# A change to a kernel

A Trainium2 kernel in raw Bass. Each change is traced through the code before it is run; then its result is given, and at the end why.

## The kernel

This version passes the check below. Parts that the changes do not touch are left out, as marked.

~~~python
from contextlib import ExitStack
import numpy as np
import concourse.bass as bass
from concourse import mybir
F32 = mybir.dt.float32
BF16 = mybir.dt.bfloat16
F16 = mybir.dt.float16
I32 = mybir.dt.int32
U32 = mybir.dt.uint32
ALU = mybir.AluOpType
ACT = mybir.ActivationFunctionType
AX = mybir.AxisListType.X
P = 128
B, S, D = 32, 512, 64
NT = S // P
# ... lines 16 to 20 left out
NQ = 16
NP = NQ // 2
# ... lines 23 to 30 left out
VC = D + 1
BANK = 512
def wait(eng, sem, value):
    if isinstance(value, int) and value <= 0:
        return
    eng.wait_ge(sem, value)
def apart(eng, passed):
    eng.sem_inc(passed, 1)
def each(ap, n):
    return ap.unsqueeze(2).broadcast_to([ap.shape[0], ap.shape[1], n])
# ... lines 41 to 46 left out
def layernorm_sums(eng, b, src, cent, sq, st, step, var_ready):
# ... lines 48 to 52 left out
    eng.tensor_tensor(cent, src, each(st[:, 1, :], D), ALU.subtract).then_inc(step, 1)
# ... lines 54 to 57 left out
def layernorm_dve(eng, b, src, cent, sq, st, dst, step, var_ready, rstd_ready, ready):
    layernorm_sums(eng, b, src, cent, sq, st, step, var_ready)
    eng.wait_ge(rstd_ready, b + 1)
    eng.tensor_tensor(dst, cent, each(st[:, 3, :], D), ALU.mult).then_inc(ready, 1)
# ... lines 62 to 67 left out
def batches(eng, body, first=0, last=B):
    body(first)
    with eng.Fori(first + 1, last, 1) as b:
        body(b)
def embed_attend_experts(nc, w, ids, turns, hid, psum):
    with ExitStack() as ctx:
        def sb(name, shape, dt=F32):
            return ctx.enter_context(nc.sbuf_tensor(name, shape, dt))
        def sem(name):
            return ctx.enter_context(nc.semaphore(name))
        def bank(n, lo, hi, parts=P):
            return psum[0:parts, n * BANK + lo:n * BANK + hi]
# ... lines 80 to 252 left out
        def _(pe):
# ... lines 254 to 279 left out
            def project(b, p):
                if p == 0:
                    pe.wait_ge(s_rsTs, b + 1)
                elif p == 1:
# ... lines 284 to 297 left out
            def scores(b, j):
                t = slice(j * P, (j + 1) * P)
                wait(pe, s_Oms, NT * b + j)
                for h in range(H0):
                    c = slice((h % 2) * D, (h % 2) * D + D)
                    o = (SCORES + h % 2) * BANK + h // 2 * P
                    last = mm(psum[:, o:o + P], rT[c, t], AT[c, h // 2, t])
                last.then_inc(s_Om, 1)
            def add_kv(b, j):
# ... lines 307 to 310 left out
                for half in range(2):
                    last = mm(psum[half * D:half * D + D, KV * BANK:KV * BANK + HP0 * D], r2[:, j, 0, :],
# ... lines 313 to 410 left out
        def _(act):
            def copy_powers(b):
                act.wait_ge(s_xpT, b + 1)
                act.copy(xpT[:, :], bank(MISC, 0, S, NF)).then_inc(s_xpTs, 1)
            def copy_r(b):
                act.wait_ge(s_rT, b + 1)
                act.copy(rT[:, :], bank(MISC, 0, S)).then_inc(s_rTs, 1)
            def copy_rs(b):
                act.wait_ge(s_rsT, b + 1)
                act.copy(rsT[:, :], bank(VA, 0, S // 2).bitcast(F16)).then_inc(s_rsTs, 1)
# ... lines 421 to 426 left out
            def copy_kv(b, j):
                act.wait_ge(s_KV, 3 * b + j + 1)
                act.copy(KVs[:, j % 2, :], bank(KV, 0, HP0 * D)).then_inc(s_KVs, 1)
            def copy_z(b):
                act.wait_ge(s_zT, b + 1)
                wait(act, s_hT, NE * b)
                act.copy(zT[:, :], bank(MISC, 0, S // 2).bitcast(F16)).then_inc(s_zTs, 1)
# ... lines 434 to 436 left out
            def copy_gates(b):
                act.wait_ge(s_wT, b + 1)
                act.copy(wT[:, :], bank(MISC, 0, P, NT * NE)).then_inc(s_wTs, 1)
# ... lines 440 to 478 left out
        def _(dve):
# ... lines 480 to 508 left out
            def attend_split(b):
                dve.wait_ge(s_rstd, b + 1)
                wait(dve, s_KV, 3 * b)
                rstd = each(lns[:, 3, :], D)
# ... lines 513 to 517 left out
            def mask(b, j):
                dve.wait_ge(s_Om, NT * b + j + 1)
                dve.tensor_tensor(Om[:, j % 2, :, :],
                                  psum[:, SCORES * BANK:(SCORES + 2) * BANK].rearrange("p (h t) -> p h t", t=P),
# ... lines 522 to 530 left out
            def expert_split(b):
                dve.wait_ge(s_zrstd, b + 1)
                wait(dve, s_zT, b)
                rstd = each(zs[:, 3, :], D)
                dve.tensor_tensor(z[:, :, :], zc[:, :, :], rstd, ALU.mult)
                dve.tensor_tensor(zp[:, :, 0, :], zc[:, :, :], rstd, ALU.mult).then_inc(s_z, 1)
                dve.wait_ge(s_z, b + 1)
                dve.tensor_tensor(zp[:, :, 1, :], z[:, :, :], zp[:, :, 0, :], ALU.subtract).then_inc(s_zp, 1)
            def best_two(b):
                base = GATE_STEPS * b
                dve.wait_ge(s_lg, b + 1)
                dve.tensor_tensor(lg[:, :, :], bank(MISC, 0, NT * NE).rearrange("p (a e) -> p a e", e=NE),
                                  w["br0"][:, :].unsqueeze(1).broadcast_to([P, NT, NE]), ALU.add).then_inc(s_lgs, 1)
                dve.wait_ge(s_lgs, b + 1)
                apart(dve, passed_dve)
                for j in range(NT):
                    dve.max(top[:, j, :], lg[:, j, :]).then_inc(s_gate, 1)
                for j in range(NT):
                    dve.wait_ge(s_gate, base + 1 + j)
                    apart(dve, passed_dve)
                    dve.max_index(topi[:, j, :], top[:, j, :], lg[:, j, :]).then_inc(s_gate, 1)
                dve.tensor_tensor(gd[:, 0, :], top[:, :, 0], top[:, :, 1], ALU.subtract).then_inc(s_gd, 1)
            def gates(b):
                base = GATE_STEPS * b
                dve.wait_ge(s_gate, base + 2 * NT)
                dve.tensor_copy(topf[:, :, :], topi[:, :, :]).then_inc(s_gate, 1)
                dve.wait_ge(s_gate, base + 1 + 2 * NT)
                for k in range(2):
                    dve.tensor_tensor(gw[:, k, :, :], w["iota8"][:, :].unsqueeze(1).broadcast_to([P, NT, NE]),
                                      each(topf[:, :, k], NE), ALU.is_equal)
                dve.wait_ge(s_th, b + 1)
                dve.tensor_scalar(gd[:, 2, :], gd[:, 1, :], 0.5, 0.5, ALU.mult, ALU.add)
                dve.tensor_scalar(gd[:, 3, :], gd[:, 1, :], -0.5, 0.5, ALU.mult, ALU.add).then_inc(s_gate, 1)
                dve.wait_ge(s_gate, base + 2 + 2 * NT)
                for k in range(2):
                    dve.tensor_tensor(gw[:, 2 + k, :, :], gw[:, k, :, :], each(gd[:, 2 + k, :], NE),
                                      ALU.mult).then_inc(s_gate, 1)
                dve.wait_ge(s_gate, base + 4 + 2 * NT)
                dve.tensor_tensor(wfull[:, :, :], gw[:, 2, :, :], gw[:, 3, :, :], ALU.add).then_inc(s_w, 1)
            def add_biases(b):
                dve.wait_ge(s_b2, b + 1)
                dve.tensor_tensor(row(hid, b), row(hid, b),
                                  bank(MISC, B2, B2 + NT * D).rearrange("p (a d) -> p a d", d=D),
                                  ALU.add).then_inc(s_b2s, 1)
            def weigh_expert(b, e):
                dve.wait_ge(s_y, NE * b + e + 1)
                wait(dve, s_add, NE * b + e + 1 - NYT)
                dve.tensor_tensor(ytmp[:, e % NYT, :, :], bank(Y, 0, NT * D).rearrange("p (a d) -> p a d", d=D),
                                  each(wfull[:, :, e], D), ALU.mult).then_inc(s_yt, 1)
            def start():
                dve.memset(xp[:, :, :, 0:1], 1.0)
                powers(0)
                attend_input(0)
                attend_split(0)
            def step(b, nxt, own, before, experts):
                for j in range(NT):
                    if j == 0 and before:
                        expert_input(b - 1)
                    if own:
                        mask(b, j)
                    if j == 0 and experts:
                        add_biases(b - 2)
                    if j == 2 and nxt:
                        attend_input(b + 1)
                    if j == 3 and nxt:
                        attend_split(b + 1)
                    if j == 3 and before:
                        best_two(b - 1)
                    if experts:
                        weigh_expert(b - 2, 2 * j)
                    if j == 0 and nxt:
                        powers(b + 1)
                    if j == 1 and before:
                        expert_split(b - 1)
                    if own:
                        residual(b, j)
                    if experts:
                        weigh_expert(b - 2, 2 * j + 1)
                if before:
                    gates(b - 1)
            steps(dve, start, step)
def windowed_attention(nc, w, hid, psum):
    with ExitStack() as ctx:
        def sb(name, shape, dt=F32):
            return ctx.enter_context(nc.sbuf_tensor(name, shape, dt))
        def sem(name):
# ... lines 617 to 623 stand in the diff
        x2 = sb("x2", [P, NT, D])
        xs = sb("xs", [P, NT, 2, D], F16)
        xsT = sb("xsT", [P, S], F16)
        sq = sb("sq", [P, QK, D])
        ss = sb("ss", [P, 3, QK])
        ra = sb("ra", [P, QK, D])
        rb = sb("rb", [P, QK, D])
        rc = sb("rc", [P, QK, D])
        qn = sb("qn", [P, QK, D])
        qs = sb("qs", [P, NQ + 2, 2, D], F16)
        qT = sb("qT", [P, 2, NQ * P], F16)
        kT = sb("kT", [P, 2, S], F16)
# ... lines 636 to 642 stand in the diff
        s_var = sem("s2_var")
        s_vt = sem("s2_vt")
        s_rstd = sem("s2_rstd")
        s_x = sem("s2_x")
        s_xh = sem("s2_xh")
        s_xl = sem("s2_xl")
        s_xT = sem("s2_xT")
        s_xTs = sem("s2_xTs")
        s_qkv = sem("s2_qkv")
        s_sq = sem("s2_sq")
        s_ssum = sem("s2_ssum")
        s_sst = sem("s2_sst")
        s_rms = sem("s2_rms")
        s_rab = sem("s2_rab")
        s_rot = sem("s2_rot")
        s_qn = sem("s2_qn")
        s_qh = sem("s2_qh")
# ... lines 660 to 665 stand in the diff
        s_e = sem("s2_e")
        s_p = sem("s2_p")
        s_pv = sem("s2_pv")
        s_rcp = sem("s2_rcp")
        s_o = sem("s2_o")
        s_oT = sem("s2_oT")
        s_oTs = sem("s2_oTs")
        s_y = sem("s2_y")
        s_h = sem("s2_h")
        passed_pool, passed_pe = (sem(f"s2_passed_{e}") for e in ("pool", "pe"))
        proj = psum[:, 0:3 * BANK]
        qk_ps = proj[:, 0:QK * D].rearrange("p (h d) -> p h d", d=D)
        v_ps = proj[:, QK * D:(QK + 1) * D]
        qT_ps = psum[:, 0:2 * BANK].bitcast(F16)
        kT_ps = psum[:, 2 * BANK:2 * BANK + P].bitcast(F16)
        y_ps = proj[:, 1280:1280 + D]
        def blocks(j):
            return 2 if j > 0 else 1
        def after(b, j, n):
            if isinstance(b, int) and NT * b + j + n >= NT * B:
                return None
            return (b + (j + n) // NT, (j + n) % NT)
        def tiles(eng, step):
            for j in range(NT):
                step(0, j)
            with eng.Fori(1, B - 1, 1) as b:
                for j in range(NT):
                    step(b, j)
            for j in range(NT):
                step(B - 1, j)
        block = ctx.enter_context(nc.Block())
        @block.gpsimd
        def _(pool):
            def norm(b):
                rstd_pool(pool, b, lns[:, 3, :], lns[:, 2, :], lns[:, 4, :], w["mhalf"][:, 0:NT], D, EPS,
                          s_var, s_vt, s_rstd, passed_pool)
            def rms(b, j, part):
                n = NT * b + j
                if part == 0:
                    pool.wait_ge(s_ssum, n + 1)
                    wait(pool, s_qn, n)
                    apart(pool, passed_pool)
                    pool.tensor_scalar(ss[:, 1, :], ss[:, 0, :], 1.0 / D, RMS_EPS, ALU.mult, ALU.add).then_inc(s_sst, 1)
                    pool.wait_ge(s_sst, n + 1)
                hs = HALVES[part]
                pool.tensor_tensor(ss[:, 2, hs], ss[:, 1, hs], w["mhalf"][:, hs], ALU.pow).then_inc(s_rms, 1)
            def window(b, j, i):
                pool.wait_ge(s_e, NP * (NT * b + j) + i + 1)
                apart(pool, passed_pool)
                p = prob[:, i % NPROB, :, :, :]
                last = pool.affine_select(out=p[:, :, 0, :], in_=p[:, :, 0, :], compare_op=ALU.is_ge, fill=0.0, base=0,
                                          pattern=[[0, 2], [1, P]], channel_multiplier=-1)
                if blocks(j) == 2:
                    last = pool.affine_select(out=p[:, :, 1, :], in_=p[:, :, 1, :], compare_op=ALU.is_ge, fill=0.0,
                                              base=0, pattern=[[0, 2], [-1, P]], channel_multiplier=1)
                last.then_inc(s_p, 1)
            def step(b, j):
                nxt, ahead = after(b, j, 1), after(b, j, 2)
                for i in range(NP):
                    window(b, j, i)
                    if i == 0 and nxt is not None:
                        rms(*nxt, 1)
                    if i == 4 and j == 1 and after(b, j, 3) is not None:
                        norm(after(b, j, 3)[0])
                    if i == 7 and ahead is not None:
                        rms(*ahead, 0)
            norm(0)
            rms(0, 0, 0)
            rms(0, 0, 1)
            rms(0, 1, 0)
            tiles(pool, step)
        @block.tensor
        def _(pe):
            def mm(out, lhsT, rhs, start=True, stop=True):
                return pe.matmul(out, lhsT, rhs, start=start, stop=stop, skip_group_check=True)
# ... lines 741 to 746 stand in the diff
                                        xs[:, j, :, :].rearrange("p a b -> p (a b)"), w["identh"][:, :])
                last.then_inc(s_xT, 1)
            def project(b, j):
# ... lines 750 to 755 stand in the diff
                    mm(proj[:, c * BANK:(c + 1) * BANK], t, w["wql"][:, c * BANK:(c + 1) * BANK], False, True)
                mm(proj[:, 2 * BANK:2 * BANK + 2 * D], t, w["wkvh"][:, :], True, False)
                mm(proj[:, 2 * BANK:2 * BANK + 2 * D], t, w["wkvl"][:, :], False, True).then_inc(s_qkv, 1)
            def transpose_qk(b, j):
                n = NT * b + j
                pe.wait_ge(s_qs, n + 1)
                wait(pe, s_oTs, 2 * n - 2)
                wait(pe, s_h, n - 1)
                for h in range(NQ):
                    pe.transpose(qT_ps[:, h * P:(h + 1) * P], flat(qs[:, h, :, :]), w["identh"][:, :])
                for k in range(2):
                    last = pe.transpose(kT_ps[:, k * P:(k + 1) * P], flat(qs[:, NQ + k, :, :]), w["identh"][:, :])
                last.then_inc(s_qkT, 1)
            def scores(b, j, i):
# ... lines 770 to 775 stand in the diff
                mm(dst, w["identb"][:, :],
                   w["wmask"][:, 2 * P - keys:2 * P].unsqueeze(1).broadcast_to([P, 2, keys]), True, False)
                for hh in range(2):
                    h = 2 * i + hh
                    last = mm(dst[:, hh, :], qT[:, j % 2, h * P:(h + 1) * P], kT[:, 0, (j + 1) * P - keys:(j + 1) * P],
                              False, True)
                last.then_inc(s_S1, 1)
            def shifted(b, j, i):
                n = NP * (NT * b + j) + i
                pe.wait_ge(s_m, n + 1)
                wait(pe, s_e, n - 1)
                for hh in range(2):
                    h = 2 * i + hh
                    lo = (5 + i % 2) * BANK + hh * 2 * P
                    nb = blocks(j)
                    mm(psum[:, lo:lo + nb * P].rearrange("p (k t) -> p k t", t=P),
                       mb[:, j % 2, h:h + 1].broadcast_to([P, P]),
                       w["nidentb"][:, :].unsqueeze(1).broadcast_to([P, nb, P]), True, False)
                    for k in range(nb):
                        dst = psum[:, lo + k * P:lo + (k + 1) * P]
                        for part in range(2):
                            last = mm(dst, kT[:, part, (j - k) * P:(j - k + 1) * P], qT[:, j % 2, h * P:(h + 1) * P],
                                      False, part == 1)
                last.then_inc(s_ST, 1)
# ... lines 800 to 815 stand in the diff
                        h = 2 * (c * NP // 2 + i)
                        last = pe.transpose(proj[:, c * BANK + i * P:c * BANK + (i + 1) * P],
                                            flat(o[:, j % 2, h:h + 2, :]), w["ident"][:, :])
                    last.then_inc(s_oT, 1)
            def output(b, j):
                n = NT * b + j
                for c in range(2):
                    pe.wait_ge(s_oTs, 2 * n + c + 1)
                    for i in range(c * NP // 2, (c + 1) * NP // 2):
                        last = mm(y_ps, oT[:, i, :], w["wo1"][:, i, :], i == 0, i == NP - 1)
                last.then_inc(s_y, 1)
            def step(b, j):
                first = isinstance(b, int) and b == 0 and j == 0
                nxt, ahead = after(b, j, 1), after(b, j, 2)
                prev = (b - 1, NT - 1) if j == 0 else (b, j - 1)
                for i in range(NP):
                    if i + 2 < NP:
                        scores(b, j, i + 2)
                    elif nxt is not None:
                        scores(*nxt, i + 2 - NP)
                    shifted(b, j, i)
                    if i >= 2:
                        weigh(b, j, i - 2)
                    elif not first:
                        weigh(*prev, i + NP - 2)
                    if i == 2 and not first:
                        transpose_out(*prev)
                    if i == 3 and not first:
                        output(*prev)
                    if i == 4 and nxt is not None:
                        transpose_qk(*nxt)
                    if i == 5 and ahead is not None:
                        if ahead[1] == 0:
                            transpose_x(ahead[0])
                        project(*ahead)
            transpose_x(0)
            project(0, 0)
            transpose_qk(0, 0)
            project(0, 1)
            scores(0, 0, 0)
            scores(0, 0, 1)
            tiles(pe, step)
            weigh(B - 1, NT - 1, NP - 2)
            weigh(B - 1, NT - 1, NP - 1)
            transpose_out(B - 1, NT - 1)
            output(B - 1, NT - 1)
        @block.scalar
        def _(act):
            def copy_xT(b):
                act.wait_ge(s_xT, b + 1)
                wait(act, s_qkv, NT * b)
                act.copy(xsT[:, :], psum[:, 0:S // 2].bitcast(F16)).then_inc(s_xTs, 1)
            def squares(b, j):
                n = NT * b + j
                act.wait_ge(s_qkv, n + 1)
                wait(act, s_ssum, n)
                wait(act, s_pv, NP * (n - 2))
                act.activation(sq[:, :, :], qk_ps, ACT.Square)
                act.copy(vv[:, j, 0:D], v_ps).then_inc(s_sq, 1)
            def split_high(b, j):
                n = NT * b + j
                act.wait_ge(s_qn, n + 1)
                wait(act, s_qkT, n)
                act.copy(qs[:, 0:NQ, 0, :], qn[:, 0:NQ, :])
                act.copy(qs[:, NQ, :, :], qn[:, NQ:QK, :].broadcast_to([P, 2, D])).then_inc(s_qh, 1)
            def copy_qk(b, j):
# ... lines 882 to 888 stand in the diff
                act.wait_ge(s_ST, n + 1)
                wait(act, s_pv, n - NPROB + 1)
                src = psum[:, (5 + i % 2) * BANK:(6 + i % 2) * BANK].rearrange("p (h k t) -> p h k t", h=2, t=P)
                act.activation(prob[:, i % NPROB, :, 0:blocks(j), :], src[:, :, 0:blocks(j), :],
                               ACT.Exp).then_inc(s_e, 1)
            def copy_out(b, j):
                n = NT * b + j
                for c in range(2):
                    act.wait_ge(s_oT, 2 * n + c + 1)
                    if c == 0:
                        wait(act, s_y, n)
                    act.copy(flat(oT[:, c * NP // 2:(c + 1) * NP // 2, :]),
                             proj[:, c * BANK:(c + 1) * BANK]).then_inc(s_oTs, 1)
            def step(b, j):
                first = isinstance(b, int) and b == 0 and j == 0
                nxt, ahead = after(b, j, 1), after(b, j, 2)
                prev = (b - 1, NT - 1) if j == 0 else (b, j - 1)
                for i in range(NP):
                    exps(b, j, i)
                    if i == 2 and not first:
                        copy_out(*prev)
                    if i == 2 and nxt is not None:
                        split_high(*nxt)
                    if i == 4 and nxt is not None:
                        copy_qk(*nxt)
                    if i == 5 and ahead is not None:
                        if ahead[1] == 0:
                            copy_xT(ahead[0])
                        squares(*ahead)
            copy_xT(0)
            squares(0, 0)
            split_high(0, 0)
            copy_qk(0, 0)
            squares(0, 1)
            tiles(act, step)
            copy_out(B - 1, NT - 1)
        @block.vector
        def _(dve):
            def norm(b):
                wait(dve, s_xl, b)
                layernorm_dve(dve, b, row(hid, b), lnc[:, :, :], lnq[:, :, :], lns, x2[:, :, :],
                              s_ln, s_var, s_rstd, s_x)
            def split_x(b):
                dve.wait_ge(s_x, b + 1)
                wait(dve, s_xT, b)
                dve.tensor_copy(xs[:, :, 0, :], x2[:, :, :]).then_inc(s_xh, 1)
                dve.wait_ge(s_xh, b + 1)
                dve.tensor_tensor(xs[:, :, 1, :], x2[:, :, :], xs[:, :, 0, :], ALU.subtract).then_inc(s_xl, 1)
            def rotate_cos(b, j, part):
                n = NT * b + j
                if part == 0:
                    dve.wait_ge(s_sq, n + 1)
                hs = HALVES[part]
                dve.tensor_tensor(ra[:, hs, :], qk_ps[:, hs, :],
                                  w["cos_t"][:, j, :].unsqueeze(1).broadcast_to([P, hs.stop - hs.start, D]), ALU.mult)
            def rotate_sin(b, j, part):
                other = qk_ps[:, :, 1 - part::2]
                sin = w["nsin_t" if part == 0 else "sin_t"][:, j, :].unsqueeze(1).broadcast_to([P, QK, D // 2])
                last = dve.tensor_tensor(rb[:, :, part::2], other, sin, ALU.mult)
                if part == 1:
                    last.then_inc(s_rab, 1)
            def rotate(b, j, part):
                n = NT * b + j
                if part == 0:
                    dve.wait_ge(s_rab, n + 1)
                hs = HALVES[part]
                last = dve.tensor_tensor(rc[:, hs, :], ra[:, hs, :], rb[:, hs, :], ALU.add)
                if part == 1:
                    last.then_inc(s_rot, 1)
            def sum_squares(b, j, part):
                n = NT * b + j
                if part == 0:
                    dve.wait_ge(s_sq, n + 1)
                hs = HALVES[part]
                last = dve.tensor_reduce(ss[:, 0, hs], sq[:, hs, :], AX, ALU.add)
                if part == 1:
                    last.then_inc(s_ssum, 1)
            def normalise(b, j, part):
                n = NT * b + j
                if part == 0:
                    dve.wait_ge(s_rot, n + 1)
                    dve.wait_ge(s_rms, 2 * n + 2)
                hs = QHALVES[part]
                last = dve.tensor_tensor(qn[:, hs, :], rc[:, hs, :], each(ss[:, 2, hs], D), ALU.mult)
                if part == 1:
                    last = dve.scalar_tensor_tensor(qn[:, NQ, :], rc[:, NQ, :], ss[:, 2, NQ:QK], w["kscale"][:, :],
                                                    ALU.mult, ALU.mult)
                    last.then_inc(s_qn, 1)
            def split_low(b, j, part):
                n = NT * b + j
                if part == 0:
                    dve.wait_ge(s_qh, n + 1)
                hs = QHALVES[part]
                dve.tensor_tensor(qs[:, hs, 1, :], qn[:, hs, :], qs[:, hs, 0, :], ALU.subtract)
                if part == 1:
                    dve.tensor_tensor(qs[:, NQ + 1, :, :], qn[:, NQ:QK, :].broadcast_to([P, 2, D]), qs[:, NQ, :, :],
                                      ALU.subtract).then_inc(s_qs, 1)
            def maximum(b, j, i):
                n = NP * (NT * b + j) + i
                dve.wait_ge(s_S1, n + 1)
                if i == 0:
                    wait(dve, s_ST, n - NP)
# ... lines 991 to 1006 stand in the diff
                dve.tensor_tensor(dst, dst, y_ps, ALU.add).then_inc(s_h, 1)
            def between(b, j, i, part):
                nxt, ahead = after(b, j, 1), after(b, j, 2)
                if i == 0 and nxt is not None:
                    rotate_sin(*nxt, part)
                if i == 1 and nxt is not None:
                    rotate(*nxt, part)
                if i == 2 and nxt is not None:
                    normalise(*nxt, part)
                if i == 3 and nxt is not None:
                    split_low(*nxt, part)
                if i == 6 and ahead is not None:
                    sum_squares(*ahead, part)
                if i == 7 and ahead is not None:
                    rotate_cos(*ahead, part)
            def step(b, j):
                first = isinstance(b, int) and b == 0 and j == 0
                nxt = after(b, j, 1)
                prev = (b - 1, NT - 1) if j == 0 else (b, j - 1)
                for i in range(NP):
                    if i + 2 < NP:
                        maximum(b, j, i + 2)
# ... lines 1029 to 1041 stand in the diff
            dve.memset(vv[:, :, D:VC], 1.0)
            norm(0)
            split_x(0)
            for first_step in (sum_squares, rotate_cos, rotate_sin, rotate, normalise, split_low):
                for part in range(2):
                    first_step(0, 0, part)
# ... lines 1048 to 1058 stand in the diff
        def sb(name, shape, dt=F32):
            return ctx.enter_context(nc.sbuf_tensor(name, shape, dt))
        def sem(name):
            return ctx.enter_context(nc.semaphore(name))
        def bank(n, lo, hi, parts=P):
            return psum[0:parts, n * BANK + lo:n * BANK + hi]
        lnc = sb("lnc3", [P, NT, D])
        lnq = sb("lnq3", [P, NT, D])
        lns = sb("lns3", [P, 5, NT])
        x3 = sb("x3", [P, NT, D])
        xT = sb("xT3", [D, S])
        gf = sb("gf", [P, FC, S])
        wcol = sb("wcol", [P, NT])
        yb = sb("yb", [P, NT, D])
        wrow = sb("wrow", [1, S])
        s_ln = sem("s3_ln")
        s_var = sem("s3_var")
        s_vt = sem("s3_vt")
        s_rstd = sem("s3_rstd")
        s_x = sem("s3_x")
        s_base = sem("s3_base")
        s_xT = sem("s3_xT")
        s_xTs = sem("s3_xTs")
        s_w = sem("s3_w")
        s_wrow = sem("s3_wrow")
        s_wall = sem("s3_wall")
        s_wback = sem("s3_wback")
        s_wcol = sem("s3_wcol")
        s_h = sem("s3_h")
        s_g = sem("s3_g")
        s_y = sem("s3_y")
        s_yb = sem("s3_yb")
        s_zw = sem("s3_zw")
        passed_pool, passed_pe, passed_dve = (sem(f"s3_passed_{e}") for e in ("pool", "pe", "dve"))
        block = ctx.enter_context(nc.Block())
        @block.sync
        def _(sp):
            def store(b):
                sp.wait_ge(s_wrow, b + 1)
                sp.dma_start(w_dram[bass.ds(b, 1), :], wrow[:, :]).then_inc(s_wall, 16)
            batches(sp, store)
            sp.wait_ge(s_wall, 16 * B)
            sp.dma_start(wall[:, :], w_dram[:, :]).then_inc(s_wback, 16)
            sp.wait_ge(s_wback, 16)
        @block.gpsimd
        def _(pool):
            batches(pool, lambda b: rstd_pool(pool, b, lns[:, 3, :], lns[:, 2, :], lns[:, 4, :],
                                              w["mhalf"][:, 0:NT], D, EPS, s_var, s_vt, s_rstd, passed_pool))
        @block.tensor
        def _(pe):
            def transpose_x(b):
                pe.wait_ge(s_x, b + 1)
                wait(pe, s_xTs, b)
                apart(pe, passed_pe)
                for j in range(NT):
                    last = pe.transpose(bank(0, j * P, j * P + P, D), x3[:, j, :], w["ident"][:, :])
                last.then_inc(s_xT, 1)
            def feed(b):
                pe.wait_ge(s_xTs, b + 1)
                wait(pe, s_wcol, b)
                wait(pe, s_wrow, b)
                for j in range(NT):
                    pe.matmul(bank(6, j, j + 1), xT[:, j * P:(j + 1) * P], w["wrf"][:, :], start=True, stop=True)
                pe.matmul(bank(7, 0, S, 1), w["wrf"][:, :], xT[:, :], start=True, stop=True).then_inc(s_w, 1)
                for c in range(FC):
                    wait(pe, s_g, FC * b)
                    pe.matmul(bank(1 + c, 0, S), w["w1f"][:, c * P:(c + 1) * P], xT[:, :], start=True,
                              stop=True).then_inc(s_h, 1)
            def out(b):
                pe.wait_ge(s_g, FC * b + FC)
                wait(pe, s_yb, b)
                for j in range(NT):
                    for c in range(FC):
                        last = pe.matmul(bank(5, j * D, j * D + D), gf[:, c, j * P:(j + 1) * P], w["w2f"][:, c, :],
                                         start=c == 0, stop=c == FC - 1)
                last.then_inc(s_y, 1)
            transpose_x(0)
            def both(b):
                feed(b - 1)
                transpose_x(b)
# ... lines 1139 to 1145 left out
        def _(act):
            def copy_xT(b):
                act.wait_ge(s_xT, b + 1)
                wait(act, s_h, FC * b)
                act.copy(xT[:, :], bank(0, 0, S, D)).then_inc(s_xTs, 1)
# ... lines 1151 to 1169 left out
        def _(dve):
# ... lines 1171 to 1176 left out
            def out(b):
# ... lines 1178 to 1184 left out
                dve.tensor_tensor(row(zw, b), yb[:, :, :], each(wcol[:, :], D), ALU.mult).then_inc(s_zw, 1)
# ... lines 1186 to 1193 left out
def select_and_store(nc, w, hid, zw, wall, psum, out):
    OG = 4
    ROUNDS = (KEEP + 1) // 8
    with ExitStack() as ctx:
        def sb(name, shape, dt=F32):
            return ctx.enter_context(nc.sbuf_tensor(name, shape, dt))
        def sem(name):
            return ctx.enter_context(nc.semaphore(name))
# ... lines 1202 to 1222 left out
        def _(dve):
# ... lines 1224 to 1247 left out
            dve.tensor_copy(selT[:, :, :].rearrange("p a b -> p (a b)"), psum[:, 0:NT * B]).then_inc(s_selTs, 1)
# ... lines 1249 to 1259 left out
        def _(pe):
            pe.wait_ge(s_sel, 1)
            for j in range(NT):
                last = pe.transpose(psum[:, j * B:(j + 1) * B], sel[:, j * P:(j + 1) * P], w["ident"][0:B, 0:B])
# ... lines 1264 to 1271 left out
SHAPES = {
# ... lines 1273 to 1276 left out
    "b2p": (NT * NE, [NT, D]), "wq1": (P, [NQ * D]), "wkv": (P, [2 * D]), "wo1": (P, [NP, D]), "qnw": (P, [D]),
# ... lines 1278 to 1281 left out
def tower(nc, a, ids, turns, out):
    with ExitStack() as ctx:
        def sb(name, shape, dt=F32):
            return ctx.enter_context(nc.sbuf_tensor(name, shape, dt))
        def sem(name):
            return ctx.enter_context(nc.semaphore(name))
# ... lines 1288 to 1302 left out
        psum = ctx.enter_context(nc.psum_tensor("psum", [P, 8 * BANK], F32))
# ... lines 1304 to 1307 left out
        with nc.Block() as block:
# ... lines 1309 to 1316 left out
            def _(pe):
                pe.wait_ge(s_load, 16 * len(SHAPES))
                for e in range(NE):
                    pe.matmul(psum[:, e:e + 1], w["w1e"][0:D, e * HID:(e + 1) * HID], w["bet"][0:D, :], start=True,
                              stop=True)
                pe.matmul(psum[:, NE:2 * NE], w["bet"][0:D, :].broadcast_to([D, P]), w["wr0"][0:D, :], start=True,
                          stop=True).then_inc(s_beta, 1)
            @block.vector
            def _(dve):
# ... lines 1326 to 1333 left out
                dve.tensor_tensor(w["b1e"][:, :], w["b1e"][:, :], psum[:, 0:NE], ALU.add)
                dve.tensor_tensor(w["br0"][:, :], w["br0"][:, :], psum[:, NE:2 * NE], ALU.add)
# ... lines 1336 to 1347 left out
        embed_attend_experts(nc, w, ids, turns, hid, psum)
        windowed_attention(nc, w, hid, psum)
        feed_forward(nc, w, hid, zw, wall, w_dram, psum)
        select_and_store(nc, w, hid, zw, wall, psum, out)
def layouts(x):
# ... lines 1353 to 1362 left out
    arrays = {
# ... lines 1364 to 1378 left out
        "wo1": f["L1_attn_wo"].T.reshape(NP, P, D).transpose(1, 0, 2),
# ... lines 1380 to 1403 left out
~~~

## The check

Each version is built for the chip and then run in the instruction-level simulator with its race detector on. The run must end, and the outputs must be finite and agree with the reference within bounds. A version can fail by a data race, a semaphore race, a deadlock, NaN or inf, wrong values, a read of memory that it has not written, or a refusal by the build. The simulator fills memory that was never written with NaN and refuses most reads of bytes that still belong to an earlier tile.

## Change 1, to the kernel above

~~~diff
--- before.py
+++ after.py
@@ -617,7 +617,8 @@
             return ctx.enter_context(nc.semaphore(name))
         HALVES = (slice(0, NP), slice(NP, QK))
         QHALVES = (slice(0, NP), slice(NP, NQ))
-        NPROB = 4
+        NDIV = NP // 2
+        NPROB = 8
         lnc = sb("lnc2", [P, NT, D])
         lnq = sb("lnq2", [P, NT, D])
         lns = sb("lns2", [P, 5, NT])
@@ -636,7 +637,7 @@
         vv = sb("vv", [P, NT, VC])
         mb = sb("mb", [P, 2, NQ], BF16)
         prob = sb("prob", [P, NPROB, 2, 2, P])
-        rcp = sb("rcp", [P, 2, 2])
+        rcp = sb("rcp", [P, 2, 4])
         o = sb("o", [P, 2, NQ, D])
         oT = sb("oT", [P, NP, P])
         s_ln = sem("s2_ln")
@@ -660,6 +661,7 @@
         s_qs = sem("s2_qs")
         s_qkT = sem("s2_qkT")
         s_qTs = sem("s2_qTs")
+        s_qTs2 = sem("s2_qTs2")
         s_S1 = sem("s2_S1")
         s_m = sem("s2_m")
         s_ST = sem("s2_ST")
@@ -741,6 +743,7 @@
             def transpose_x(b):
                 pe.wait_ge(s_xl, b + 1)
                 wait(pe, s_qTs, NT * b)
+                wait(pe, s_qTs2, NT * b)
                 apart(pe, passed_pe)
                 for j in range(NT):
                     last = pe.transpose(psum[:, j * P // 2:(j + 1) * P // 2].bitcast(F16),
@@ -750,6 +753,7 @@
                 n = NT * b + j
                 pe.wait_ge(s_xTs, b + 1)
                 wait(pe, s_qTs, n)
+                wait(pe, s_qTs2, n)
                 t = xsT[:, j * P:(j + 1) * P]
                 for c in range(2):
                     mm(proj[:, c * BANK:(c + 1) * BANK], t, w["wqh"][:, c * BANK:(c + 1) * BANK], True, False)
@@ -770,6 +774,8 @@
                 n = NP * (NT * b + j) + i
                 if i == 0:
                     pe.wait_ge(s_qTs, NT * b + j + 1)
+                if i == NP // 2:
+                    pe.wait_ge(s_qTs2, NT * b + j + 1)
                 wait(pe, s_m, n - 1)
                 keys = P * blocks(j)
                 dst = psum[:, (3 + i % 2) * BANK:(3 + i % 2) * BANK + 2 * keys].rearrange("p (h k) -> p h k", h=2)
@@ -800,16 +806,17 @@
             def weigh(b, j, i):
                 n = NP * (NT * b + j) + i
                 pe.wait_ge(s_p, n + 1)
-                wait(pe, s_o, n)
+                if i % 2 == 0:
+                    wait(pe, s_o, NDIV * (NT * b + j) + i // 2)
                 for hh in range(2):
-                    lo = 7 * BANK + hh * VC
+                    lo = 7 * BANK + (2 * (i % 2) + hh) * VC
                     for k in range(blocks(j)):
                         last = mm(psum[:, lo:lo + VC], prob[:, i % NPROB, hh, k, :], vv[:, j - k, :], k == 0,
                                   k == blocks(j) - 1)
                 last.then_inc(s_pv, 1)
             def transpose_out(b, j):
                 n = NT * b + j
-                pe.wait_ge(s_o, NP * (n + 1))
+                pe.wait_ge(s_o, NDIV * (n + 1))
                 wait(pe, s_rab, n + 3 if after(b, j, 2) is not None else 0)
                 for c in range(2):
                     for i in range(NP // 2):
@@ -882,7 +889,7 @@
                 n = NT * b + j
                 act.wait_ge(s_qkT, n + 1)
                 wait(act, s_ST, NP * (n - 1))
-                act.copy(qT[:, j % 2, :], qT_ps)
+                act.copy(qT[:, j % 2, 0:NP * P], qT_ps[:, 0:NP * P])
                 act.copy(kT[:, :, j * P:(j + 1) * P], kT_ps.rearrange("p (k t) -> p k t", t=P)).then_inc(s_qTs, 1)
             def exps(b, j, i):
                 n = NP * (NT * b + j) + i
@@ -991,16 +998,21 @@
                 src = psum[:, (3 + i % 2) * BANK:(3 + i % 2) * BANK + 2 * P * blocks(j)]
                 dve.tensor_reduce(mb[:, j % 2, 2 * i:2 * i + 2], src.rearrange("p (h k) -> p h k", h=2), AX,
                                   ALU.max).then_inc(s_m, 1)
-            def divide(b, j, i):
-                n = NP * (NT * b + j) + i
-                dve.wait_ge(s_pv, n + 1)
-                if i == 0:
-                    wait(dve, s_oT, 2 * (NT * b + j) - 2)
-                pv = psum[:, 7 * BANK:7 * BANK + 2 * VC].rearrange("p (h c) -> p h c", c=VC)
-                dve.reciprocal(rcp[:, i % 2, :], pv[:, :, D]).then_inc(s_rcp, 1)
-                dve.wait_ge(s_rcp, n + 1)
-                dve.tensor_tensor(o[:, j % 2, 2 * i:2 * i + 2, :], pv[:, :, 0:D], each(rcp[:, i % 2, :], D),
+            def divide(b, j, k):
+                t = NT * b + j
+                dve.wait_ge(s_pv, NP * t + 2 * k + 2)
+                if k == 0:
+                    wait(dve, s_oT, 2 * t - 2)
+                pv = psum[:, 7 * BANK:7 * BANK + 4 * VC].rearrange("p (h c) -> p h c", c=VC)
+                dve.reciprocal(rcp[:, k % 2, :], pv[:, :, D]).then_inc(s_rcp, 1)
+                dve.wait_ge(s_rcp, NDIV * t + k + 1)
+                dve.tensor_tensor(o[:, j % 2, 4 * k:4 * k + 4, :], pv[:, :, 0:D], each(rcp[:, k % 2, :], D),
                                   ALU.mult).then_inc(s_o, 1)
+            def copy_q(b, j):
+                n = NT * b + j
+                dve.wait_ge(s_qkT, n + 1)
+                wait(dve, s_ST, NP * (n - 1))
+                dve.tensor_copy(qT[:, j % 2, NP * P:], qT_ps[:, NP * P:]).then_inc(s_qTs2, 1)
             def residual(b, j):
                 dve.wait_ge(s_y, NT * b + j + 1)
                 dst = row(hid, b)[:, j, :]
@@ -1029,13 +1041,15 @@
                     elif nxt is not None:
                         maximum(*nxt, i + 2 - NP)
                     between(b, j, i, 0)
-                    if i >= 2:
-                        divide(b, j, i - 2)
-                    elif not first:
-                        divide(*prev, i + NP - 2)
+                    if i in (3, 5, 7):
+                        divide(b, j, (i - 3) // 2)
+                    if i == 1 and not first:
+                        divide(*prev, NDIV - 1)
                     between(b, j, i, 1)
                     if i == 3 and not first:
                         residual(*prev)
+                    if i == 4 and nxt is not None:
+                        copy_q(*nxt)
                     if i == 4 and j == 1 and after(b, j, 3) is not None:
                         norm(after(b, j, 3)[0])
                         split_x(after(b, j, 3)[0])
@@ -1048,11 +1062,11 @@
             for first_step in (sum_squares, rotate_cos):
                 for part in range(2):
                     first_step(0, 1, part)
+            copy_q(0, 0)
             maximum(0, 0, 0)
             maximum(0, 0, 1)
             tiles(dve, step)
-            divide(B - 1, NT - 1, NP - 2)
-            divide(B - 1, NT - 1, NP - 1)
+            divide(B - 1, NT - 1, NDIV - 1)
             residual(B - 1, NT - 1)
 def feed_forward(nc, w, hid, zw, wall, w_dram, psum):
     with ExitStack() as ctx:
~~~

### Trace

1. Hunks in order.
- Constants: `NDIV = NP // 2` = 4 is added and `NPROB` goes from 4 to 8, so `prob` has 8 slots.
- `rcp` becomes `[P, 2, 4]`.
- New semaphore `s_qTs2`.
- `transpose_x`: extra wait `s_qTs2 >= NT * b`.
- `project`: extra wait `s_qTs2 >= n`.
- `scores`: at `i == NP // 2` an extra wait on `s_qTs2`.
- `weigh`: waits on `s_o` only at even `i`, with counts in `NDIV`; writes bank 7 at `(2 * (i % 2) + hh) * VC`.
- `transpose_out`: `s_o >= NDIV * (n + 1)`.
- `copy_qk` on ScalarE copies only columns 0 to `NP * P` of `qT`.
- `divide` covers four heads per call; `copy_q` is new on VectorE and increments `s_qTs2`.
- VectorE `step`: divides at i = 3, 5, 7 and, for the previous tile, i = 1; `copy_q(*nxt)` at i = 4.
- VectorE prologue: `copy_q(0, 0)` after the tile (0, 1) sums; epilogue: one divide.

2. `prob` slots. One slot is 2 * 2 * 128 * 4 = 2048 bytes, so growth is 8 KiB per partition. `exps` waits on `s_pv >= n - NPROB + 1` = n - 7. At n = 8 that is 1, which is `weigh` of n = 0, the last reader of slot 0. At n = 31 it is 24, reached after `weigh` of 23, the last reader of slot 7. The reuse is ordered. The SBUF total cannot be formed, since the weight shapes and the tower's buffers are left out.

3. Bank 7 packing. VC = 65, so pair parts start at 0, 65, 130, 195 and end at 260 of 512 fp32 columns; one bank. The groups run one after another on TensorE: each head has `start` at k = 0 and closes at its last k before the next head starts, so a later start clearing the bits never meets an open sum. Data in the earlier columns stays, as the Trainium skill's PSUM page says the flag clears bits, not data. `divide(k)` waits on `s_pv >= NP * t + 2 * k + 2`: for t = 0, k = 0 that is 2, both pairs written. `weigh` at i = 2 waits on `s_o >= 1`, the first divide; at tile 1, i = 0, on 4, which is k = 3 of tile 0. An odd `i` follows its even neighbour in TensorE order and only the even one's divide could conflict, which has already been waited for. No bank conflict.

4. `divide` operands. `rcp[:, k % 2, :]` is [P, 4]; `pv[:, :, D]` is [P, 4]; `o[:, j % 2, 4 * k:4 * k + 4, :]` is [P, 4, 64], and k = 3 ends at head 16. One PSUM tensor input each. `s_rcp` reaches NDIV * t + k + 1 exactly, one increment per call. `s_o` is 4 per tile, so `transpose_out` for n = 0 waits on 4. The calls in `step` give k = 0, 1, 2 at i = 3, 5, 7 and k = 3 in the next tile's i = 1; the epilogue gives the last k = 3. The counts agree.

5. Is there a wait cycle in the steady loop around `divide`? In TensorE step t, `weigh(i - 2)` at i = 2 to 7 covers 0 to 5 and the next step's i = 0, 1 cover 6 and 7. `weigh` 0 and 1 come at i = 2 and 3, VectorE divides k = 0 at i = 3. The `weigh` of 2 at i = 4 needs that divide. VectorE reaches it after `maximum(5)`, whose `scores(5)` TensorE issues at i = 3, before `weigh(1)`. It progresses.

6. The split of `qT`. `qT_ps` is banks 0 and 1 read as fp16, 2048 columns; `NP * P` = 1024 is the bank boundary, so ScalarE reads bank 0 and VectorE bank 1. `scores` at i = 4 is heads 8 and 9, columns 1024 on, where the new wait sits. `shifted` follows `s_m`, hence that `scores`. Reuse of the `qT` slot: `copy_q` waits on `s_ST >= NP * (n - 1)`, all of tile n - 2. Writers of bank 1 afterwards: `project(n + 1)` waits on `s_qTs2 >= n + 1`, so the read is finished. Order of data is covered; the price is that `project` now depends on VectorE reaching `copy_q`.

7. Does that dependency hold in the prologue? TensorE runs `transpose_x(0)`, `project(0, 0)`, `transpose_qk(0, 0)`, `project(0, 1)`. For the first, `wait(pe, s_qTs2, 0)` returns without a wait; likewise `project(0, 0)` with n = 0. `project(0, 1)` has n = 1, so it waits on `s_qTs2 >= 1`. The only increment of `s_qTs2` is in `copy_q`, and the first one is `copy_q(0, 0)`.

8. What VectorE does before `copy_q(0, 0)`. It runs the six first steps for tile (0, 0), which need `s_sq >= 1`, `s_rms >= 2`, `s_qh >= 1`; all come from tile 0's projection and close. Then the loop `for first_step in (sum_squares, rotate_cos)` calls `first_step(0, 1, part)`. `sum_squares(0, 1, 0)` has n = 1 and does `dve.wait_ge(s_sq, n + 1)`, that is `s_sq >= 2`. The added `copy_q(0, 0)` is the line after this loop.

9. Who brings `s_sq` to 2? `squares` on ScalarE increments once per call; `squares(0, 0)` gives 1. `squares(0, 1)` does `act.wait_ge(s_qkv, n + 1)`, that is `s_qkv >= 2`. `s_qkv` is incremented only by the last matmul of `project`: `project(0, 0)` gives 1, `project(0, 1)` gives 2. So VectorE waits for ScalarE, ScalarE for TensorE's `project(0, 1)`, and that for `copy_q(0, 0)`, later on VectorE's own queue. ScalarE's `copy_qk(0, 0)` before `squares(0, 1)` needs `s_qkT >= 1`, which does arrive, and it brings `s_qTs` to 1 but not `s_qTs2`. The cycle is closed, with every value a Python integer, on any timing.

10. The steady loop, for comparison. VectorE calls `copy_q(t + 1)` at i = 4 and `sum_squares(t + 2)` at i = 6, so there the copy precedes the sums. Only the prologue has the reverse order. The Trainium skill's PSUM page says the VectorE queue is strict FIFO, so `copy_q(0, 0)` cannot pass the blocked sum.

11. Weighing. The data ordering of the new copies and of the packed bank 7 holds on the printed lines, and nothing printed points to a refusal by the build. The prologue cycle of steps 7 to 9 is certain on every schedule and stops the second stage before its first scores. The forecast is a hang: TensorE on `s_qTs2`, ScalarE on `s_qkv`, VectorE on `s_sq`.

Verdict before the run: it deadlocks (chance of passing: 3 in 100).

### Result

The version deadlocked.

~~~text
DeadlockException: Deadlock detected!
simulate(): machine quiescent with 52 timeline(s) still parked — deadlock:
  core 0 I-3560: parked on SemWait { wait: SyncWait { sync_type: semaphore, id: 169, ant_name: Some("s2_ssum"), wait_mode: sem_ge_imm, wait_value: Some(2), wait_reg: None }, receive_overhead_ns: 8 }
  core 0 I-4141: parked on SemWait { wait: SyncWait { sync_type: semaphore, id: 179, ant_name: Some("s2_qTs2"), wait_mode: sem_ge_imm, wait_value: Some(1), wait_reg: None }, receive_overhead_ns: 29 }
~~~

## Trying a fix

Steps 7 to 9 found this cycle. `s2_qTs2` parked at 1 is TensorE in `project(0, 1)`; `s2_ssum` parked at 2 is GpSimd in `rms(0, 1, 0)`, downstream of `sum_squares(0, 1)`. A repair must issue `copy_q(0, 0)` before VectorE waits on `s_sq >= 2`.

~~~diff
--- before.py
+++ after.py
@@ -1060,8 +1060,8 @@
                 for part in range(2):
                     first_step(0, 0, part)
+            copy_q(0, 0)
             for first_step in (sum_squares, rotate_cos):
                 for part in range(2):
                     first_step(0, 1, part)
-            copy_q(0, 0)
             maximum(0, 0, 0)
             maximum(0, 0, 1)
~~~

After `split_low(0, 0)`, `transpose_qk(0, 0)` can bring `s_qkT` to 1, so `copy_q(0, 0)` runs and releases `project(0, 1)`, then `squares(0, 1)` and the sums. No count changes. The run reached simulation, so the larger `prob` fitted. The loop already copies before it sums. What remains is a race or cycle in the steady loop or the last tiles that the early stop hid; the printed waits show none. Chance of passing: 92 in 100.

The patched version passed the check.

The pass confirms that the deadlock is gone, in the simulator; the patched version was not run on a chip. The patch cures the fault and gives up no part of the change. The sums of tile (0, 1) depended on this copy already, through `project(0, 1)`, so the move makes them wait for nothing new. The "must" in the try is too strict: a copy of that half on ScalarE before `squares(0, 1)`, with the increment of `s_qTs2`, would break the cycle as well. The packed bank 7, the eight `prob` slots and the split `qT` copy passed together, and no run tested any of them alone.

## Why change 1 failed

A wait can be met only if its increment does not stand, on an in-order queue, behind work that itself needs that wait to pass. The rule comes from the code's waits together with in-order issue, and the Trainium skill's PSUM page calls the VectorE queue strict FIFO. Before the change, `copy_qk(0, 0)` copied all of `qT` on ScalarE, ahead of `squares(0, 1)`. A chip would hang too; that is not run.

The trace in hindsight. The forecast was right, and steps 7 to 9 decided it. The printed TensorE wait confirms step 7. The trace did not list Pool's wait on `s2_ssum` at 2, which follows from the same block. The pass of the patched version agrees with steps 2 to 6 in the simulator. Step 2 left the SBUF total open because sizes are left out; the build and the passing run close it.

To carry over. When work moves to another engine under a new semaphore, check in the prologue, the loop and the last tiles that each increment stands, on its engine, before every wait that can pass only after a consumer has waited for that increment.
